# A change to a kernel

A Trainium2 kernel in Tile. Each change is traced through the code before it is run; then its result is given, and at the end why.

## The inputs

From the reference program:

~~~python
kernel_name = 'mk_gps_d1_gnn_r8_a1f707'
~~~

The reference program's inputs, by name, type and shape:

~~~text
x: float32 [1250, 512]
src: int32 [40000]
dst: int32 [40000]
edge_attr_20: float32 [40000, 20]
edge_attr_3: float32 [40000, 3]
edge_weight: float32 [40000]
L0_gnn_W_in2f_s: float32 [128, 128]
L0_gnn_W_in2f_v: float32 [128, 128]
L0_gnn_Wf1: float32 [20, 128]
L0_gnn_bf1: float32 [128]
L0_gnn_Wf2: float32 [128, 768]
L0_gnn_bf2: float32 [768]
L0_gnn_W1_s: float32 [256, 128]
L0_gnn_W1_v: float32 [256, 128]
L0_gnn_W2_s: float32 [128, 128]
L0_gnn_W2_v: float32 [128, 128]
L0_mix_Wq: float32 [512, 512]
L0_mix_bq: float32 [512]
L0_mix_Wk: float32 [512, 512]
L0_mix_bk: float32 [512]
L0_mix_Wv: float32 [512, 512]
L0_mix_bv: float32 [512]
L0_mix_Wo: float32 [512, 512]
L0_mix_bo: float32 [512]
L0_mix_gamma: float32 [512]
L0_mix_beta: float32 [512]
L0_ffn_router_w: float32 [8, 512]
L0_ffn_w_gate: float32 [8, 512, 1024]
L0_ffn_w_up: float32 [8, 512, 1024]
L0_ffn_w_down: float32 [8, 1024, 512]
~~~

## The kernel

This version passes the check below. Parts that the changes do not touch are left out, as marked.

~~~python
import math
from contextlib import ExitStack
import concourse.bass as bass
import concourse.tile as tile
from concourse import mybir
from concourse.masks import make_identity
from concourse.ap import dram_disjoint_views
from concourse._compat import with_exitstack
F32 = mybir.dt.float32
F32R = mybir.dt.float32r
BF16 = mybir.dt.bfloat16
F16 = mybir.dt.float16
I32 = mybir.dt.int32
AF = mybir.ActivationFunctionType
OP = mybir.AluOpType
AX = mybir.AxisListType
PSUM = bass.MemoryType.PSUM
DRAM = bass.MemoryType.DRAM
P = 128
N = 1250
D = 512
C = 128
E = 40000
NT = (N + P - 1) // P
NCH = (E + P - 1) // P
GC = 4
GL = 8
LE = GL * P
NG = (E + LE - 1) // LE
WN = 42
R1 = N + P
OV = 6 * P
RO = 3 * R1
RS = 39 * P
MW = 8 * 128 + 16
RBF = 20
NH = 8
NE = 8
HID = 1024
NB = 3
SB = NT
NS = NE * SB
LN_EPS = 1e-5
# ... lines 44 to 46 left out
BIG = 1.0e30
NPIECES = [(0, 512), (512, 1024), (1024, N)]
def rows(t):
    return min(P, N - t * P)
@with_exitstack
def gps_layer(ctx: ExitStack, tc: tile.TileContext, a, out):
    nc = tc.nc
    V, S, T, G = nc.vector, nc.scalar, nc.tensor, nc.gpsimd
    consts = ctx.enter_context(tc.tile_pool(name="consts", bufs=1))
    dram = ctx.enter_context(tc.tile_pool(name="dram", bufs=1, space=DRAM))
    def row_bcast(pool, name, width):
        t = pool.tile([P, width], F32, name=name + "_b")
        nc.sync.dma_start(t, bass.AP(tensor=a[name].tensor, offset=a[name].offset,
                                     ap=[[0, P], [1, width]]))
        return t
    x = consts.tile([P, NT, D], F32, name="x")
    S.preload_act_table_set("natural_log_exp_and_others")
    ident = consts.tile([P, P], F32, name="ident")
    make_identity(nc, ident)
    jp = consts.tile([P, P], I32, name="jp")
    G.iota(jp, pattern=[[1, P]], base=0, channel_multiplier=-1)
    lower = consts.tile([P, P], F32, name="lower")
    V.tensor_scalar(lower, jp, 0.0, None, op0=OP.is_lt)
    trash_i = consts.tile([P, 1], I32, name="trash_i")
    G.iota(trash_i, pattern=[[0, 1]], base=N, channel_multiplier=1)
    trash = consts.tile([P, 1], F32, name="trash")
    V.tensor_copy(trash, trash_i)
    place = consts.tile([P, 1], F32, name="place")
    V.tensor_scalar(place, trash, -float(N), None, op0=OP.add)
    one = consts.tile([P, 1], F32, name="one")
    V.memset(one, 1.0)
    trash1 = consts.tile([P, 1], F32, name="trash1")
    V.tensor_scalar(trash1, trash, 1.0, None, op0=OP.add)
    num_i = consts.tile([P, P], I32, name="num_i")
    G.iota(num_i, pattern=[[1, P]], base=0, channel_multiplier=0)
    num = consts.tile([P, P], F32, name="num")
    V.tensor_copy(num, num_i)
    before = consts.tile([P, P], BF16, name="before")
    V.tensor_scalar(before, jp, 0.0, None, op0=OP.is_gt)
    ones_b = consts.tile([P, P], BF16, name="ones_b")
    V.memset(ones_b, 1.0)
    first_i = consts.tile([P, NE], I32, name="first_i")
    G.iota(first_i, pattern=[[SB * P, NE]], base=0, channel_multiplier=0)
    first_slot = consts.tile([P, NE], F32, name="first_slot")
    V.tensor_copy(first_slot, first_i)
    e_i = consts.tile([P, NE], I32, name="e_i")
    G.iota(e_i, pattern=[[-1, NE]], base=NE, channel_multiplier=0)
    e_rank = consts.tile([P, NE], F32, name="e_rank")
    V.tensor_copy(e_rank, e_i)
    zd = dram.tile([N, D], F32, name="zd")
    table = dram.tile([N, D], F32, name="table")
    tab3 = dram.tile([3, N, D], BF16, name="tab3")
    sums = dram.tile([RS, MW], F32, name="sums")
    sum_views = dram_disjoint_views(sums, 3)
    f_hi = dram.tile([RBF, NCH * P], F32, name="f_hi")
    f_lo = dram.tile([RBF, NCH * P], F32, name="f_lo")
    rel_d = dram.tile([NG, LE], BF16, name="rel_d")
    to_d = dram.tile([P, NCH], F16, name="to_d")
    yb_d = dram.tile([9, NCH * P], BF16, name="yb_d")
    def rsqrt(pool, r, v, width, n=P):
        y = pool.tile([P, width], F32, name="rs_y")
        S.activation(y[:n], v, AF.Ln)
        S.activation(y[:n], y[:n], AF.Exp, scale=-0.5)
        h = pool.tile([P, width], F32, name="rs_h")
        V.tensor_mul(h[:n], y[:n], y[:n])
        V.tensor_mul(h[:n], h[:n], v)
        V.tensor_scalar(h[:n], h[:n], -0.5, 1.5, op0=OP.mult, op1=OP.add)
        V.tensor_mul(r, y[:n], h[:n])
    def norm_stats(pool, src):
        mv = pool.tile([P, NT, 2], F32, name="mv")
        V.memset(mv, 1.0)
        for t in range(NT):
            n = rows(t)
            st = pool.tile([P, 6], F32, name="bnst", bufs=3)
            V.bn_stats(st[:n], src[:n, t, :])
            V.bn_aggr(mv[:n, t, :], st[:n])
        ve = pool.tile([P, NT], F32, name="ve")
        V.tensor_scalar(ve, mv[:, :, 1], LN_EPS, None, op0=OP.add)
        r = pool.tile([P, NT], F32, name="rstd")
        rsqrt(pool, r, ve, NT)
        return mv, r
    def normed(dst, src, mv, r, t):
        n = rows(t)
        V.tensor_scalar(dst, src, mv[:n, t, 0:1], r[:n, t:t + 1],
                        op0=OP.subtract, op1=OP.mult)
    def softplus_shifted(pool, dst, src, n, w, bias=None, scale=1.0):
        b = 0.0 if bias is None else bias
        u = pool.tile([P, w], F32, name="sp_u")
# ... lines 135 to 137 left out
        r = pool.tile([P, w], F32, name="sp_r")
# ... lines 139 to 145 left out
    epool = ep.enter_context(tc.tile_pool(name="epool", bufs=1))
    ry0 = epool.tile([P, NCH], F32, name="ry0")
    yc = epool.tile([P, NCH, 3], F32, name="yc")
    to_f = epool.tile([P, NCH], F32, name="to_f")
    row_i = epool.tile([P, NCH], I32, name="row_i")
    jb_i = epool.tile([1, NG], I32, name="jb_i")
    bad_i = epool.tile([1, 1], I32, name="bad_i")
    p2s = ExitStack()
    k2 = {}
    def edge_constants():
        p2 = p2s.enter_context(tc.tile_pool(name="p2", bufs=1, side="right"))
        k2['w1r'] = w1r = p2.tile([96, C], F32, name="w1r")
# ... lines 158 to 165 left out
        k2['w1s'] = w1s = p2.tile([96, C], F32R, name="w1s")
# ... lines 167 to 169 left out
        for k in range(3):
            st = p2.tile([96, LE], F32R, name=f"st{k}")
# ... lines 172 to 174 left out
        k2['w2r'] = w2r = p2.tile([P, 4 * C], F32, name="w2r")
# ... lines 176 to 178 left out
        k2['w2s'] = w2s = p2.tile([P, 2, 4 * C], F32R, name="w2s")
# ... lines 180 to 182 left out
        k2['b2r'] = b2r = p2.tile([64, 4 * C], F32, name="b2r")
# ... lines 184 to 188 left out
        k2['b2s'] = b2s = p2.tile([64, 4 * C], F32R, name="b2s")
        V.tensor_copy(b2s, b2r)
        V.tensor_sub(b2s[32:64], b2r[32:64], b2s[32:64].bitcast(F32))
        k2['half'] = half = p2.tile([P, 1], F32, name="half")
        V.memset(half, 0.5)
        wn_i = p2.tile([P, 1], I32, name="wn_i")
        k2['win_no'] = win_no = p2.tile([P, 1], F32, name="win_no")
# ... lines 196 to 199 left out
        sel_f = p2.tile([9, 3, WN], F32, name="sel_f")
        k2['sel'] = sel = p2.tile([9, 3, WN], BF16, name="sel")
# ... lines 202 to 206 left out
    ones_r = epool.tile([P, P], F32R, name="ones_r")
    PASSES = ((1, 0), (0, 1), (0, 0))
    with tc.tile_pool(name="p1", bufs=1) as p1, \
            tc.tile_pool(name="p1w", bufs=2) as p1w, \
            tc.tile_pool(name="ptw", bufs=2) as ptw, \
            tc.tile_pool(name="ps1", bufs=3, space=PSUM) as ps1, \
            tc.tile_pool(name="ps1k", bufs=2, space=PSUM) as ps1k, \
            tc.tile_pool(name="ps1c", bufs=1, space=PSUM) as ps1c, \
            ExitStack() as top, ExitStack() as kvx, \
            tc.manual_schedule():
        tc.keep_in_program_order(S.preload_act_table_set("natural_log_exp_and_others"))
        ps1kv = kvx.enter_context(tc.tile_pool(name="ps1kv", bufs=1, space=PSUM))
        gamma_b, beta_b = (p1.tile([P, D], F32, name=k + "_b") for k in ("gamma", "beta"))
        kvo = p1.tile([P, 2, 4, D], F32R, name="kvo")
        ksum = p1.tile([P, 4, 2], F32, name="ksum")
        bias_r = p1.tile([P, 2, D], F32R, name="bias_r")
        w_in = p1.tile([P, 2, 2, C], F32R, name="w_in")
        wk, wv = (p1.tile([P, 2, 4, D], F32R, name=k) for k in ("wk", "wv"))
        kv = p1.tile([P, 4, P], F32, name="kv")
        nil = p1.tile([1, 2 * (P + 2)], F32R, name="nil")
        vts = [p1.tile([P, 4, P + 2], F32, name=f"vt{k}") for k in range(2)]
        pkv = [ps1kv.tile([P, 2, P + 2], F32, name=f"pkv{k}") for k in range(2)]
        bad = p1.tile([P, 2], F32, name="bad")
        ZW = MW // 8
        zero = p1.tile([P, ZW], F32, name="zero")
        def zero_sums(k):
            nc.sync.dma_start(
                sums[k * P:(k + 1) * P, :].rearrange("p (j c) -> p j c", j=8),
                zero[:, None, :].to_broadcast([P, 8, ZW]))
        def start():
            to_i = p1.tile([P, 2, NCH], I32, name="to_i")
            nc.sync.dma_start(to_i[:, 1], a["to_n"])
            nc.sync.dma_start(to_i[:, 0], a["to_pc"])
            to_h = p1.tile([P, NCH], F16, name="to_h")
# ... lines 241 to 249 left out
            for k in range(2):
                T.matmul(pkv[k].rearrange("p j c -> p (j c)"), nil[:, :P], nil,
                         start=True, stop=False)
        def product(ps, n, lhs, rhs, b):
            h = slice(64 * (b // 2), 64 * (b // 2) + 64)
            T.matmul(ps[:n], ones_r[h, :n], bias_r[h, b % 2, :], start=True, stop=False)
            k = 0
            for l, r_ in PASSES:
                for j in range(4):
                    k += 1
                    T.matmul(ps[:n], lhs[:, l, j, :n], rhs[:, r_, j, :], start=False, stop=(k == 12))
        def blocks(k):
            if k == "Wo":
                return [a[k][j * P:(j + 1) * P, :] for j in range(4)]
            v = a[k][C:D, :].rearrange("(c i) f -> i c f", i=3)
            return [a[k][0:C, :]] + [v[i] for i in range(3)]
        def split_weights(parts, eng):
            raws = {}
            todo = [(dst, j, src) for dst, k in parts for j, src in enumerate(blocks(k))]
            for i in range(0, len(todo) + 2, 2):
                for k in (i, i + 1):
                    if k < len(todo):
                        raws[k] = p1w.tile([P, D], F32, name="w_raw", bufs=4)
# ... lines 273 to 280 left out
        def by_two(steps):
            for _ in steps:
                next(steps, None)
                yield
        def small_weights():
            w_raw = p1w.tile([P, 2, C], F32, name="w_in_raw", bufs=1)
            nc.sync.dma_start(w_raw[:, 0, :], a["W_in2f_s"])
            nc.sync.dma_start(w_raw[:, 1, :], a["W_in2f_v"])
            pb = top.enter_context(tc.tile_pool(name="pb", bufs=1, side="right"))
            b_raw = pb.tile([P, 2, D], F32, name="b_raw")
            G.memset(b_raw, 0.0)
            for b, k in enumerate(("bk", "bv", "bq", "bo")):
                for o in (0, 32):
                    o += 64 * (b // 2)
                    nc.sync.dma_start(b_raw[o:o + 1, b % 2, :],
                                      a[k].rearrange("(o d) -> o d", o=1))
            ones = pb.tile([P, P], F32, name="ones")
            V.memset(ones, 1.0)
            V.tensor_copy(ones_r, ones)
            yield
            yield
            S.copy(w_in[:, 0], w_raw)
            G.tensor_sub(w_in[:, 1], w_raw, w_in[:, 0].bitcast(F32))
            G.tensor_copy(bias_r, b_raw)
            for o in (32, 96):
                G.tensor_sub(bias_r[o:o + 32], b_raw[o:o + 32], bias_r[o:o + 32].bitcast(F32))
            top.close()
            yield
            for w, k in ((gamma_b, "gamma"), (beta_b, "beta")):
                nc.sync.dma_start(w, bass.AP(tensor=a[k].tensor, offset=a[k].offset,
                                             ap=[[0, P], [1, D]]))
            yield
            yield from by_two(directions())
            yield from features()
        def norm_steps(src, dst, n, k):
            bn = p1w.tile([P, 6], F32, name=k + "bn")
            mv1 = p1w.tile([P, 2], F32, name=k + "mv")
            V.bn_stats(bn[:n], src)
            V.bn_aggr(mv1[:n], bn[:n])
            ve, r1, y, h = (p1w.tile([P, 1], F32, name=k + v) for v in ("ve", "r1", "y", "h"))
            V.tensor_scalar(ve[:n], mv1[:n, 1:2], LN_EPS, None, op0=OP.add)
            S.activation(y[:n], ve[:n], AF.Ln)
            S.activation(y[:n], y[:n], AF.Exp, scale=-0.5)
            yield
            V.tensor_mul(h[:n], y[:n], y[:n])
            V.tensor_mul(h[:n], h[:n], ve[:n])
            V.tensor_scalar(h[:n], h[:n], -0.5, 1.5, op0=OP.mult, op1=OP.add)
            V.tensor_mul(r1[:n], y[:n], h[:n])
            V.tensor_scalar(dst, src, mv1[:n, 0:1], r1[:n], op0=OP.subtract, op1=OP.mult)
            yield
        def load_x(t):
            xin = p1w.tile([P, D], F32, name="xin", bufs=3)
            nc.sync.dma_start(xin[:rows(t)], a["x"][t * P:t * P + rows(t), :])
            return xin
        def by_feature(t, got):
            n = rows(t)
            zT = p1w.tile([P, 2, 4, P], F32R, name="zT", bufs=4)
            ps = ps1.tile([P, 4, P], F32, name="ps")
# ... lines 339 to 346 left out
            yield
            got.append(zT)
        def elu1(dst, ps, n):
            e = p1w.tile([P, D], F32, name="elu_e")
            S.activation(e[:n], ps[:n], AF.Exp)
            yield
            V.tensor_scalar(e[:n], e[:n], 1.0, None, op0=OP.min)
            V.scalar_tensor_tensor(dst, ps[:n], 0.0, e[:n], op0=OP.max, op1=OP.add)
            yield
        def node(t):
# ... lines 357 to 359 left out
            yield
            yield from norm_steps(xin[:n], x[:n, t, :], n, "x")
            got = []
            yield from by_feature(t, got)
            zT, = got
            pk = ps1k.tile([P, D], F32, name="pk")
            product(pk, n, zT, wk, 0)
            yield
            pv = ps1k.tile([P, D], F32, name="pk")
            product(pv, n, zT, wv, 1)
            kb = p1w.tile([P, D], F32, name="kb", bufs=4)
            yield from elu1(kb[:n], pk, n)
            vt = vts[t % 2]
            S.copy(vt[:n, :, :P], pv[:n].rearrange("p (j c) -> p j c", j=4))
            pt = ps1.tile([P, 4, C], F32, name="ps")
# ... lines 375 to 382 left out
            tb = p1w.tile([P, D], F32, name="tb")
# ... lines 384 to 387 left out
            for l in range(3):
                t3 = p1w.tile([P, D], BF16, name="t3", bufs=3)
# ... lines 390 to 395 left out
        def values_out():
# ... lines 397 to 403 left out
            for j in range(2):
                ws.append(p1w.tile([P, D], F32, name="w_raw", bufs=4))
                nc.sync.dma_start(ws[j], blocks("Wo")[j])
            yield
            pkt = ps1.tile([P, 4, P], F32, name="ps")
# ... lines 409 to 411 left out
            kvt = p1.tile([P, 4, P], F32, name="kvt")
            S.copy(kvt, pkt)
            yield
            for j in range(4):
                po = ps1.tile([P, D], F32, name="ps")
# ... lines 417 to 419 left out
                if j < 2:
                    ws.append(p1w.tile([P, D], F32, name="w_raw", bufs=4))
# ... lines 422 to 425 left out
        def queries(t):
# ... lines 427 to 430 left out
            pq = ps1k.tile([P, D], F32, name="pk")
            product(pq, n, zT, wq, 2)
            yield
            qf = p1w.tile([P, D], F32, name="kb", bufs=4)
# ... lines 435 to 438 left out
            def transposed():
                pt = psq.tile([P, 4, P], F32, name="pt")
                for j in range(4):
                    T.transpose(pt[:, j, :n], qf[:n, j * P:(j + 1) * P], ident[:n, :n])
                return pt
            pt = transposed()
            yield
            qT = p1w.tile([P, 4, P], F32, name="qT")
            S.copy(qT[:, :, :n], pt[:, :, :n])
            yield
            pden = ps1.tile([P, NH], F32, name="ps")
# ... lines 450 to 453 left out
            den = p1w.tile([P, NH], F32, name="den")
# ... lines 455 to 461 left out
            qT = p1w.tile([P, 2, 4, P], F32R, name="zT", bufs=4)
# ... lines 463 to 467 left out
            po = ps1k.tile([P, D], F32, name="pk")
            product(po, n, qT, kvo, 3)
            yield
            y = p1w.tile([P, D], F32, name="tb")
# ... lines 472 to 479 left out
        pos = p1.tile([P, 2], F16, name="pos")
        cnt = p1.tile([P, NCH, 4], F32, name="cnt")
        CB = P // 2
        pcs = ps1c.tile([P, 2, CB, 4], F32, name="pcs")
        QC = 10
        ids_of, eqs = {}, {}
        def counted(k):
            for j0, j1, lo, hi in ((0, 2, 0, NCH), (2, 3, 0, NCH - 1), (3, 4, 2, NCH)):
                u0, u1 = max(lo, k * CB), min(hi, (k + 1) * CB)
                S.copy(cnt[:, u0:u1, j0:j1], pcs[:, k % 2, u0 - k * CB:u1 - k * CB, j0:j1])
        def load_ids(q):
            lo, hi = max(q - 1, 0), min(q + QC + 2, NCH)
            ids = ptw.tile([P, (QC + 3) * P], F16, name="ids", bufs=3)
            nc.sync.dma_start(ids[:, :(hi - lo) * P],
                              bass.AP(tensor=to_d.tensor, offset=to_d.offset + lo * P,
                                      ap=[[0, P], [1, (hi - lo) * P]]))
            ids_of[q] = ids
        def compare(d):
            q = d // QC * QC
            lo = max(q - 1, 0)
            a0, a1 = max(d - 1, 0), min(d + 3, NCH)
            eq = ptw.tile([P, 4, P], F16, name="eq", bufs=2 * EQ)
            V.tensor_scalar(eq[:, :a1 - a0, :].rearrange("p c e -> p (c e)"),
                            ids_of[q][:, (a0 - lo) * P:(a1 - lo) * P],
                            to_f[:, d:d + 1], None, op0=OP.is_equal)
            eqs[d] = eq
            if d % QC == QC - 1 and d + 1 + 2 * QC < NCH:
                load_ids(d + 1 + 2 * QC)
        def count(d):
            eq, a0 = eqs.pop(d), max(d - 1, 0)
            for c, k in ((d, 0), (d - 1, 2), (d + 2, 3)):
                if 0 <= c < NCH:
                    w = 2 if k == 0 else 1
                    T.matmul(pcs[:, c // CB % 2, c % CB, k:k + w], eq[:, c - a0, :], pos[:, :w],
                             start=True, stop=True)
            if d % CB == 1 and d > CB:
                counted(d // CB - 1)
# ... lines 517 to 541 left out
        def targets():
            pt_ = top.enter_context(tc.tile_pool(name="pt", bufs=1, side="right"))
            own_i = pt_.tile([P, 2, NCH], I32, name="own_i")
            nc.sync.dma_start(own_i, bass.AP(tensor=a["base"].tensor, offset=a["base"].offset,
                                             ap=[[0, P], [1, 2 * NCH]]))
            two = pt_.tile([P, NCH], F32, name="two")
            V.tensor_scalar(two, cnt[:, :, 1], -0.5, place, op0=OP.mult, op1=OP.add)
            V.tensor_scalar(two, two, 0.0, None, op0=OP.is_gt)
            near = pt_.tile([P, NCH], F32, name="near")
# ... lines 551 to 557 left out
            many = pt_.tile([P, NCH], BF16, name="many")
            V.scalar_tensor_tensor(many, cnt[:, :, 0], 2.5, near, op0=OP.is_gt, op1=OP.add)
            pm = ps1.tile([P, NCH], F32, name="ps")
            T.matmul(pm, before, many, start=True, stop=True)
            pt = ps1.tile([P, NCH], F32, name="ps")
            T.matmul(pt, ones_b, many, start=True, stop=True)
            yield
            run = [pt_.tile([P, NCH], F32, name=f"run{k}") for k in range(2)]
            V.tensor_copy(run[0], pt)
            k, d = 0, 1
            while d < NCH:
                V.tensor_copy(run[1 - k][:, :d], run[k][:, :d])
                V.tensor_add(run[1 - k][:, d:], run[k][:, d:], run[k][:, :NCH - d])
                k, d = 1 - k, 2 * d
                yield
            slot = pt_.tile([P, NCH], F32, name="slot")
# ... lines 574 to 576 left out
            mx = pt_.tile([P, 1], F32, name="mx")
            V.tensor_scalar(mx, run[k][:, NCH - 1:], OV + 0.5, None, op0=OP.is_gt)
            bsum = pt_.tile([P, 1], F32, name="bsum")
            V.tensor_add(bsum, bad[:, 0:1], bad[:, 1:2])
            V.tensor_add(bsum, bsum, mx)
            bb = pt_.tile([P, 1], BF16, name="bb")
            V.tensor_copy(bb, bsum)
            pb = ps1.tile([P, 1], F32, name="ps")
            T.matmul(pb, ones_b, bb, start=True, stop=True)
            yield
            V.tensor_copy(bad_i, pb[0:1, :])
            own = pt_.tile([P, NCH], F32, name="own")
            base = pt_.tile([P, 2, NCH], F32, name="base")
# ... lines 590 to 606 left out
            yield
            top.close()
            yield from edge_constants()
        def directions():
            pd = top.enter_context(tc.tile_pool(name="pd", bufs=1, side="right"))
            wt = pd.tile([P, NCH], F32, name="wt")
# ... lines 613 to 618 left out
            for k in ("r_pc", "r_n"):
                r3 = pd.tile([P, NCH, 3], F32, name="r3")
                yb = pd.tile([P, 3, NCH], F32, name="yb")
# ... lines 622 to 628 left out
                ss = pd.tile([P, NCH], F32, name="ss")
                V.tensor_reduce(ss, sq, AX.X, OP.add)
                yield
                ir = pd.tile([P, NCH], F32, name="ir")
                rsqrt(pd, ir, ss, NCH)
                yield
                irb = ir[:, :, None].to_broadcast([P, NCH, 3])
                if k == "r_pc":
                    V.scalar_tensor_tensor(yc, r3, Y1 / Y0, irb, op0=OP.mult, op1=OP.mult)
                    yield
                    yield
                    continue
                V.scalar_tensor_tensor(yb.rearrange("p i c -> p c i"), r3,
                                       Y1 / Y0 / math.sqrt(3.0), irb, op0=OP.mult, op1=OP.mult)
                yield
                for l in range(3):
                    y3 = pd.tile([P, 3, NCH], BF16, name="y3", bufs=2)
# ... lines 646 to 651 left out
                    yield
            top.close()
            pd = top.enter_context(tc.tile_pool(name="pd", bufs=1, side="right"))
            fg_i = pd.tile([NG, LE], I32, name="fg_i")
# ... lines 656 to 659 left out
            fg = pd.tile([NG, LE], F32, name="fg")
            V.tensor_copy(fg, fg_i)
            yield
            jb = pd.tile([NG, 1], F32, name="jb")
# ... lines 664 to 667 left out
            rel = pd.tile([NG, LE], BF16, name="rel")
# ... lines 669 to 682 left out
            jb_r = p1.tile([1, NG], I32, name="jb_r")
            nc.sync.dma_start(jb_r, a["from_g"][:, 0:1].rearrange("g o -> o g"))
            yield
            jb_f = p1.tile([1, NG], F32, name="jb_f")
# ... lines 687 to 691 left out
            yield
            top.close()
        FP = 10
        FW = RBF * NCH // FP
        flat = [d.rearrange("k e -> (k e)").rearrange("(p w) -> p w", p=P)
                for d in (a["fT"], f_hi[:, :], f_lo[:, :])]
        def features():
            pfp = top.enter_context(tc.tile_pool(name="pf", bufs=3, side="right"))
            fs = {}
            for q in range(FP + 2):
                if q < FP:
                    fs[q] = [pfp.tile([P, FW], F32 if k == "fr" else F32R, name=k)
                             for k in ("fr", "fh", "fl")]
                    nc.sync.dma_start(fs[q][0], flat[0][:, q * FW:(q + 1) * FW])
                if 1 <= q <= FP:
                    fr, fh, fl = fs[q - 1]
                    S.copy(fh, fr)
                    G.tensor_sub(fl, fr, fh.bitcast(F32))
                if q >= 2:
                    cols = slice((q - 2) * FW, (q - 1) * FW)
                    nc.sync.dma_start(flat[1][:, cols], fs[q - 2][1].bitcast(F32))
                    nc.sync.dma_start(flat[2][:, cols], fs[q - 2][2].bitcast(F32))
                yield
            top.close()
            ready.append(True)
        EQ, ZF, ZS = 6, 1, 50
        R0 = 1
        jobs = []
        start()
        attending, ready = [], []
        def advance():
            done = [j for j in jobs if next(j, j) is j]
            for j in done:
                jobs.remove(j)
        zeros = iter(range(RS // P))
        at_round = [0]
        def rounds(k):
            for _ in range(k):
                advance()
                at_round[0] += 1
                if at_round[0] > ZF and (at_round[0] % 2 == 0 or at_round[0] > ZS):
                    z = next(zeros, None)
                    if z is not None:
                        zero_sums(z)
        jobs += [node(0), small_weights(), split_weights([(wk, "Wk"), (wv, "Wv")], V)]
        rounds(3)
        jobs += [node(1)]
        rounds(3)
        jobs.append(same_targets())
        for t in range(2, NT):
            jobs.insert(t, node(t))
            rounds(3)
        rounds(6)
        wq = p1.tile([P, 2, 4, D], F32R, name="wk")
        jobs.append(split_weights([(wq, "Wq")], G))
        rounds(6)
        jobs.append(values_out())
        rounds(2)
        with tc.tile_pool(name="psq", bufs=2, space=PSUM) as psq:
            for t in range(NT):
                jobs.append(queries(t))
                rounds(3)
                if t == 2:
                    attending.append(True)
            while jobs:
                rounds(1)
            for z in zeros:
# ... lines 759 to 761 left out
    with p2s, tc.tile_pool(name="ps2", bufs=2, space=PSUM) as ps2:
        p2x = ExitStack()
        p2w = p2x.enter_context(tc.tile_pool(name="p2w", bufs=2))
# ... lines 765 to 767 left out
        def load_group(g):
# ... lines 769 to 773 left out
            rb = p2w.tile([W3, LE], BF16, name="rb", bufs=3)
            nc.sync.dma_start(rb[:, :w], bass.AP(tensor=rel_d.tensor, offset=rel_d.offset + lo,
                                                 ap=[[0, W3], [1, w]]))
            yr = p2w.tile([9, LE], BF16, name="yr", bufs=3)
            nc.sync.dma_start(yr[:, :w], yb_d[:, lo:lo + w])
            j = nc.values_load(jb_i[0:1, g:g + 1], engines=[mybir.EngineType.SP],
                               min_val=0, max_val=N - WN,
                               skip_runtime_bounds_check_because="it is clamped to that above")
            t3 = p2w.tile([W3, D], BF16, name="t3", bufs=3)
            tv = p2w.tile([W3, C], F32, name="tv", bufs=3)
# ... lines 784 to 788 left out
        def hots_start(g):
            _, rb, _, _, _ = groups[g]
            w = min(LE, NCH * P - g * LE)
            ha = p2w.tile([W3, LE], BF16, name="ha")
            V.tensor_scalar(ha[:, :w], rb[:, :w], win_no[:W3], None, op0=OP.is_equal)
            hb = p2w.tile([W3, LE], F32, name="hb")
            hots[g] = (ha, hb)
        def half_w(hg):
            return min(GC * P, NCH * P - hg * GC * P)
        def hots_y(hg):
            g, o = hg // 2, (hg % 2) * GC * P
            w = half_w(hg)
            ha, hb = hots[g]
            yr = groups[g][2]
            py = ps2.tile([P, GC * P], F32, name="ph", bufs=1)
            T.matmul(py[:W3, :w], sel.rearrange("k i n -> k (i n)"), yr[:, o:o + w],
                     start=True, stop=True)
            pyb[hg] = py
        def hots_b(hg):
            g, o = hg // 2, (hg % 2) * GC * P
            w = half_w(hg)
            ha, hb = hots[g]
            V.tensor_mul(hb[:, o:o + w], ha[:, o:o + w], pyb.pop(hg)[:W3, :w])
        def hidden_units(hg):
            st, o = groups[hg // 2][0], (hg % 2) * GC * P
            w = half_w(hg)
            ph = ps2.tile([P, GC * P], F32, name="ph", bufs=1)
            T.matmul(ph[:, :w], w1s, st[:, o:o + w], start=True, stop=True)
            u = p2w.tile([P, GC * P], F32, name="u")
            S.activation(u[:, :w], ph[:, :w], AF.Abs)
            yield
            h = p2w.tile([P, GC * P], F32, name="h")
            V.tensor_scalar(h[:, :w], ph[:, :w], 0.0, None, op0=OP.max)
            S.activation(u[:, :w], u[:, :w], AF.Exp, scale=-1.0)
            yield
            S.activation(u[:, :w], u[:, :w], AF.Ln, bias=half, scale=0.5)
            yield
            G.tensor_add(h[:, :w], h[:, :w], u[:, :w])
            yield
            yield
            hs = p2w.tile([P, 2, GC * P], F32R, name="hs", bufs=4)
            S.copy(hs[:, 0, :w], h[:, :w])
            yield
            V.tensor_sub(hs[:, 1, :w], h[:, :w], hs[:, 0, :w].bitcast(F32))
            hidden[hg] = hs
        def products(c):
            hg, k = divmod(c, GC)
            g = hg // 2
            cols = slice(k * P, (k + 1) * P)
            eo = slice((c % GL) * P, (c % GL + 1) * P)
            pw = ps2.tile([P, 4, C], F32, name="pw")
            hs = hidden[hg]
            pwf = pw.rearrange("p j f -> p (j f)")
            T.matmul(pwf, ones_r[0:64], b2s, start=True, stop=False)
            for x_, y_ in ((1, 0), (0, 1), (0, 0)):
                T.matmul(pwf, hs[:, x_, cols], w2s[:, y_], start=False, stop=(x_ + y_ == 0))
            filt[c] = pw
            pg = ps2.tile([P, 4, C], F32, name="pg")
            _, _, _, t3, tv = groups[g]
            ha, hb = hots[g]
            T.matmul(pg.rearrange("p j f -> p (j f)"), ha[:, eo], t3, start=True, stop=True)
            took[c] = pg
        def dots(hg, k):
            c = hg * GC + k
            if c >= NCH:
                return
            if k == 0:
                dotp[hg] = ps2.tile([P, GC, C], F32, name="pd")
            eo = slice((c % GL) * P, (c % GL + 1) * P)
            T.matmul(dotp[hg][:, k, :], hots[hg // 2][1][:, eo], groups[hg // 2][4],
                     start=True, stop=True)
        scaled, whole = {}, {}
        def scale(c):
            w = p2w.tile([P, 4, C], F32, name="w", bufs=3)
            S.activation(w, filt.pop(c), AF.Copy, scale=ry0[:, c:c + 1])
            scaled[c] = w
        def messages(c):
            w, pg, pd = scaled.pop(c), took.pop(c), dotp[c // GC]
            m = p2w.tile([P, 9 * C + 16], F32, name="m", bufs=5)
            mb = m[:, :9 * C].rearrange("p (j f) -> p j f", j=9)
            G.tensor_copy(m[:, 9 * C:], to_f[:, c:c + 1].to_broadcast([P, 16]))
            V.tensor_mul(mb[:, 0:2, :], pg[:, 0:1, :].to_broadcast([P, 2, C]), w[:, 0:2, :])
            V.tensor_mul(mb[:, 6:9, :], pg[:, 1:4, :], w[:, 3:4, :].to_broadcast([P, 3, C]))
            V.tensor_mul(mb[:, 2, :], pd[:, c % GC, :], w[:, 2, :])
            V.tensor_scalar(mb[:, 3, :], mb[:, 0, :], yc[:, c, 0:1], None, op0=OP.mult)
            whole[c] = m
        def added(c):
            m = whole.pop(c)
            mb = m[:, :9 * C].rearrange("p (j f) -> p j f", j=9)
            for i in (1, 2):
                S.activation(mb[:, 3 + i, :], mb[:, 0, :], AF.Copy, scale=yc[:, c, i:i + 1])
            G.indirect_dma_start(
                out=sum_views[c % 3][:, :],
                out_offset=bass.IndirectOffsetOnAxis(ap=row_i[:, c:c + 1], axis=0),
                in_=m[:, C:], in_offset=None, compute_op=OP.add)
        NHG = (NCH + GC - 1) // GC
        with tc.manual_schedule():
# ... lines 886 to 893 left out
            for hg in range(3):
                for _ in hidden_units(hg):
                    pass
# ... lines 897 to 901 left out
            for c in range(NCH):
# ... lines 903 to 912 left out
                if k == 0 and hg + 3 < NHG:
                    running.append(hidden_units(hg + 3))
                running = [r for r in running if next(r, r) is not r]
                if k == 0 and hg % 2 == 0 and hg // 2 + 1 < NG:
                    hots_start(hg // 2 + 1)
# ... lines 918 to 921 left out
            added(NCH - 1)
        p2x.close()
        pl = p2x.enter_context(tc.tile_pool(name="pl", bufs=2))
        def add_first(o, idc, k, dst):
            px = ps2.tile([P, P], F32, name="ph", bufs=1)
            idb = pl.tile([P, P], F32, name="idb")
            V.tensor_copy(idb, idc.to_broadcast([P, P]))
            T.transpose(px, idb, ident)
            same = pl.tile([P, P], F32, name="same")
            V.tensor_scalar(same, px, idc, None, op0=OP.is_equal)
            scr = pl.tile([P, P], F32, name="scr")
            cn = pl.tile([P, 1], F32, name="cn")
            V.scalar_tensor_tensor(scr, px, idc, lower, op0=OP.is_equal, op1=OP.mult, accum_out=cn)
            off = pl.tile([P, 1], F32, name="off")
            V.tensor_sub(off, trash, idc)
            V.scalar_tensor_tensor(off, cn, 0.5, off, op0=OP.is_gt, op1=OP.mult)
            ri = pl.tile([P, 1], I32, name="ri")
            V.scalar_tensor_tensor(ri, off, float(k * R1), idc, op0=OP.add, op1=OP.add)
            acc = pl.tile([P, MW], F32, name="acc")
            V.memset(acc[:, 8 * C:], 0.0)
            for hf in range(2):
                pa = ps2.tile([P, 4 * C], F32, name="pw")
                T.matmul(pa, same, o[:, hf * 512:(hf + 1) * 512], start=True, stop=True)
                S.copy(acc[:, hf * 512:(hf + 1) * 512], pa)
            G.indirect_dma_start(out=dst[:, :],
                                 out_offset=bass.IndirectOffsetOnAxis(ap=ri[:, 0:1], axis=0),
                                 in_=acc, in_offset=None, compute_op=OP.add)
        with tc.manual_schedule():
            late = []
            for b in range(OV // P):
                o = pl.tile([P, MW], F32, name="o", bufs=OV // P)
                nc.sync.dma_start(o, sums[RO + b * P:RO + (b + 1) * P, :])
                late.append(o)
            for b, o in enumerate(late):
                idc = pl.tile([P, 1], F32, name="idc")
# ... lines 957 to 959 left out
        with tc.If(bad_v > 0):
            zs = pl.tile([P, MW], F32, name="zs")
            V.memset(zs, 0.0)
            nc.sync.dma_start(sums[:, :].rearrange("(t p) c -> p t c", p=P),
                              zs[:, None, :].to_broadcast([P, RS // P, MW]))
            fr = pl.tile([RBF + 1, P], F32, name="fr_s")
            V.memset(fr, 1.0)
            one_r = pl.tile([1, P], F32, name="one_s")
            V.memset(one_r, 1.0)
            with tc.For_i(0, NCH, 1) as c:
                nc.sync.dma_start(fr[:RBF, :], a["fT"][:, bass.ds(c * P, P)])
                fi = pl.tile([P, 1], I32, name="fi_s")
                nc.sync.dma_start(fi, a["from_g"].rearrange("g e -> (g e)")[bass.ds(c * P, P)]
                                  .rearrange("(p o) -> p o", o=1))
                yk, rk, tk = (pl.tile([P, w], F32, name=f"{k}_s")
# ... lines 975 to 978 left out
                ph = ps2.tile([P, P], F32, name="ph", bufs=1)
                T.matmul(ph, w1r[:RBF + 1, :], fr, start=True, stop=True)
                u, h = (pl.tile([P, P], F32, name=f"{k}_s") for k in ("u", "h"))
# ... lines 982 to 985 left out
                pw = ps2.tile([P, 4, C], F32, name="pw")
                T.matmul(pw.rearrange("p j f -> p (j f)"), h, w2r, start=True, stop=False)
                T.matmul(pw.rearrange("p j f -> p (j f)"), one_r, b2r[0:1], start=False, stop=True)
                w = pl.tile([P, 4, C], F32, name="w_s")
                S.activation(w, pw, AF.Copy, scale=rk)
                g = pl.tile([P, 4, C], F32, name="g_s")
# ... lines 992 to 994 left out
                m = pl.tile([P, 9, C], F32, name="m_s")
                dot = pl.tile([P, C], F32, name="dot_s")
# ... lines 997 to 1009 left out
    with tc.tile_pool(name="p3", bufs=1) as p3, \
            tc.tile_pool(name="p3w", bufs=2) as p3w, \
            tc.tile_pool(name="ps3", bufs=8, space=PSUM) as ps3:
        w1 = p3.tile([P, 2, 2, C], F32, name="w1")
        nc.sync.dma_start(w1[:, 0], a["W1_s"].rearrange("(f k) c -> f k c", k=2))
        nc.sync.dma_start(w1[:, 1], a["W1_v"].rearrange("(f k) c -> f k c", k=2))
        w2 = p3.tile([P, 2, C], F32, name="w2")
# ... lines 1017 to 1019 left out
        for t in range(NT):
            n = rows(t)
            ld = [p3w.tile([P, 8, C], F32, name=f"s{k}") for k in range(3)]
# ... lines 1023 to 1028 left out
            sT = p3w.tile([P, 8, P], F32, name="sT")
            for hf in range(2):
                pt = ps3.tile([P, 4, P], F32, name="ps")
# ... lines 1032 to 1034 left out
            p1t = ps3.tile([P, 4, P], F32, name="ps")
# ... lines 1036 to 1040 left out
            h = p3w.tile([P, 4, P], F32, name="h")
            softplus_shifted(p3w, h[:, 0, :n], p1t[:, 0, :n], n, P, scale=i1)()
            V.tensor_scalar(h[:, 1:4, :n], p1t[:, 1:4, :n], i1, None, op0=OP.mult)
            po = ps3.tile([P, 4, C], F32, name="ps")
# ... lines 1045 to 1050 left out
    with tc.tile_pool(name="p4", bufs=1) as p4, \
            tc.tile_pool(name="p4w", bufs=2) as p4w, \
            tc.tile_pool(name="ps4", bufs=8, space=PSUM) as ps4:
        spare = p4.tile([P, D], F32, name="spare")
        V.memset(spare, 0.0)
        nc.sync.dma_start(out[N:N + P, :], spare)
        rw = p4.tile([P, 4, NE], F32, name="rw")
        nc.sync.dma_start(rw, a["rwT"].rearrange("(j p) e -> p j e", p=P))
        lg = p4.tile([P, NT, NE], F32, name="lg")
        V.memset(lg, 0.0)
        mv, r = norm_stats(p4w, x)
        for t in range(NT):
            n = rows(t)
            z = p4w.tile([P, D], F32, name="z")
# ... lines 1065 to 1067 left out
            pt = ps4.tile([P, 4, P], F32, name="ps")
            for j in range(4):
                T.transpose(pt[:, j, :n], z[:n, j * P:(j + 1) * P], ident[:n, :n])
            zT = p4w.tile([P, 4, P], F32, name="zT")
            S.copy(zT[:, :, :n], pt[:, :, :n])
            pl = ps4.tile([P, NE], F32, name="ps")
# ... lines 1074 to 1079 left out
        dmy_i = p4.tile([P, NT], I32, name="dmy_i")
        G.iota(dmy_i, pattern=[[P, NT]], base=1, channel_multiplier=1)
        tok = p4.tile([P, NT], F32, name="tok")
        V.tensor_copy(tok, dmy_i)
        valid = p4.tile([P, NT], F32, name="valid")
        V.tensor_scalar(valid, tok, float(N), None, op0=OP.is_le)
        oh = p4.tile([P, 2, NT, NE], F32, name="oh")
        def best(l, k):
            top = p4.tile([P, NT], F32, name=f"top{k}")
            V.tensor_reduce(top, l, AX.X, OP.max)
            eq = p4.tile(shape, F32, name=f"eq{k}")
            V.tensor_tensor(eq, l, top[:, :, None].to_broadcast(shape), OP.is_equal)
            V.tensor_mul(eq, eq, rank)
            first = p4.tile([P, NT], F32, name=f"first{k}")
            V.tensor_reduce(first, eq, AX.X, OP.max)
            V.tensor_tensor(oh[:, k], rank, first[:, :, None].to_broadcast(shape), OP.is_equal)
            return top
        top1 = best(lg, 0)
        lg2 = p4.tile(shape, F32, name="lg2")
        V.scalar_tensor_tensor(lg2, oh[:, 0], -BIG, lg, op0=OP.mult, op1=OP.add)
        top2 = best(lg2, 1)
        gate = p4.tile([P, 2, NT], F32, name="gate")
# ... lines 1102 to 1108 left out
        mb = p4.tile([P, NT + 1, NE], BF16, name="mb")
        V.memset(mb, 0.0)
        V.tensor_add(mb[:, :NT], oh[:, 0], oh[:, 1])
        pos = ps4.tile([P, NT + 1, NE], F32, name="ps")
        T.matmul(pos, before, mb, start=True, stop=False)
# ... lines 1114 to 1117 left out
        slots = p4.tile(shape, F32, name="slots")
        V.tensor_add(slots, pos[:, :NT], first_slot[:, None, :].to_broadcast(shape))
        cnt = p4.tile([1, NE], F32, name="cnt")
        V.tensor_copy(cnt, pos[0:1, NT, :])
        V.tensor_mul(oh, oh, slots[:, None].to_broadcast([P, 2, NT, NE]))
        slot = p4.tile([P, 2, NT], F32, name="slot")
        V.tensor_reduce(slot, oh, AX.X, OP.add)
        si = p4.tile([P, 2, NT], I32, name="si")
        V.tensor_copy(si, slot)
        ri = p4.tile([P, 2, NT], I32, name="ri")
        V.tensor_scalar(ri, si, P - 1, None, op0=OP.bitwise_and)
        V.tensor_scalar(si, si, 7, None, op0=OP.arith_shift_right)
        row = p4.tile([P, 2, NT], F32, name="row")
        blk = p4.tile([P, 2, NT], F32, name="blk")
        V.tensor_copy(row, ri)
        V.tensor_copy(blk, si)
        idv = p4.tile([P, NT], F32, name="idv")
        V.tensor_mul(idv, tok, valid)
        with tc.tile_pool(name="p4t", bufs=1) as p4t:
            at_row = p4t.tile([P, 2 * NT, P], F32, name="at_row")
            at_blk = p4t.tile([P, 2, NT, NS], F32, name="at_blk")
            id_blk = p4t.tile([P, 2 * NT, NS], F32, name="id_blk")
# ... lines 1140 to 1151 left out
            pid = ps4.tile([P, NS], F32, name="ps")
            for i in range(2 * NT):
                T.matmul(pid, at_row[:, i, :], id_blk[:, i, :], start=(i == 0), stop=(i == 2 * NT - 1))
            pwt = ps4.tile([P, NS], F32, name="ps")
# ... lines 1156 to 1158 left out
        wts = p4.tile([P, NS], F32, name="wts")
        V.tensor_copy(wts, pwt)
        ids = p4.tile([P, NS], F32, name="ids")
        V.tensor_copy(ids, pid)
        idg = p4.tile([P, NS], I32, name="idg")
        V.tensor_scalar(idg, ids, -1.0, 0.0, op0=OP.add, op1=OP.max)
        off = p4.tile([P, NS], F32, name="off")
        V.tensor_scalar(off, ids, 0.0, trash1, op0=OP.is_equal, op1=OP.mult)
        ida = p4.tile([P, NS], I32, name="ida")
        V.scalar_tensor_tensor(ida, ids, -1.0, off, op0=OP.add, op1=OP.add)
        def gather_rows(dst, idx):
            G.indirect_dma_start(out=dst, out_offset=None, in_=zd[:, :],
                                 in_offset=bass.IndirectOffsetOnAxis(ap=idx, axis=0))
        def add_rows(src, idx):
            G.indirect_dma_start(out=out, out_offset=bass.IndirectOffsetOnAxis(ap=idx, axis=0),
                                 in_=src, in_offset=None, compute_op=OP.add)
        with tc.tile_pool(name="p5w", bufs=10) as p5w, \
                tc.tile_pool(name="p5r", bufs=3) as p5r, \
                tc.tile_pool(name="p5", bufs=1) as p5, \
                tc.tile_pool(name="p5x", bufs=2) as p5x:
            def piece(src):
                raw = p5r.tile([P, src.shape[1] * src.shape[2]], F32, name="raw")
                nc.sync.dma_start(raw.rearrange("p (j f) -> p j f", j=src.shape[1]), src)
                hl = p5w.tile([P, 2, raw.shape[1]], F32R, name="hl")
                S.copy(hl[:, 0], raw)
                V.tensor_sub(hl[:, 1], raw, hl[:, 0].bitcast(F32))
                return hl.rearrange("p h (j f) -> p h j f", j=src.shape[1])
            PASSES = ((1, 0), (0, 1), (0, 0))
            CAP = NB * P
            for e in range(NE):
                xT = p5x.tile([P, 2, 4, CAP], F32R, name="xT")
                for b in range(NB):
                    s = e * SB + b
                    xg = p4w.tile([P, D], F32, name="xg", bufs=4)
                    gather_rows(xg, idg[:, s:s + 1])
                    pt = ps4.tile([P, 4, P], F32, name="ps")
# ... lines 1195 to 1199 left out
                act = p5.tile([P, 2, 8, CAP], F32R, name="act")
                for c in range(4):
# ... lines 1202 to 1204 left out
                    for h in range(2):
                        q = 2 * c + h
                        hs = slice(h * P, (h + 1) * P)
                        pg, pu = (ps4.tile([P, 512], F32, name="ps") for _ in range(2))
# ... lines 1209 to 1215 left out
                        sl = p4w.tile([P, CAP], F32, name="sl")
# ... lines 1217 to 1222 left out
                for b in range(NB):
                    s = e * SB + b
                    cols = slice(b * P, (b + 1) * P)
                    py = ps4.tile([P, D], F32, name="ps")
# ... lines 1227 to 1232 left out
                    y = p4w.tile([P, D], F32, name="y", bufs=3)
                    S.activation(y, py, AF.Copy, scale=wts[:, s:s + 1])
                    add_rows(y, ida[:, s:s + 1])
        nbf = p4.tile([1, NE], F32, name="nbf")
        nbi = p4.tile([1, NE + 1], I32, name="nbi")
# ... lines 1238 to 1241 left out
        mx = p4.tile([1, 1], F32, name="mx")
# ... lines 1243 to 1245 left out
        with tc.If(most > NB), tc.tile_pool(name="p6", bufs=1) as p6:
            for e in range(NE):
                nb = nc.values_load(nbi[0:1, e:e + 1], min_val=0, max_val=SB)
                with tc.For_i(NB, nb, 1) as b:
                    wg, wu = (p6.tile([P, 4, HID], F32, name=k) for k in ("wg", "wu"))
                    wd = p6.tile([P, 8, D], F32, name="wd")
                    for w, k in ((wg, "w_gate"), (wu, "w_up"), (wd, "w_down")):
                        nc.sync.dma_start(w, a[k][e].rearrange("(j p) f -> p j f", p=P))
                    gi, ai = (p6.tile([P, 1], I32, name=k) for k in ("gi", "ai"))
                    wt = p6.tile([P, 1], F32, name="wt1")
                    for d, s in ((gi, idg), (ai, ida), (wt, wts)):
                        V.tensor_copy(d, s[:, bass.ds(b + e * SB, 1)])
                    xg = p6.tile([P, D], F32, name="xg")
                    gather_rows(xg, gi[:, 0:1])
                    pt = ps4.tile([P, 4, P], F32, name="ps")
                    for j in range(4):
                        T.transpose(pt[:, j, :], xg[:, j * P:(j + 1) * P], ident)
                    xT = p6.tile([P, 4, P], F32, name="xT")
                    S.copy(xT, pt)
                    act = p6.tile([P, 8, P], F32, name="act")
                    for q in range(8):
                        hs = slice(q * P, (q + 1) * P)
                        pg, pu = (ps4.tile([P, P], F32, name="ps") for _ in range(2))
# ... lines 1269 to 1273 left out
                    py = ps4.tile([P, D], F32, name="ps")
                    for q in range(8):
                        T.matmul(py, act[:, q, :], wd[:, q, :], start=(q == 0), stop=(q == 7))
                    y = p6.tile([P, D], F32, name="y")
                    V.tensor_scalar(y, py, wt, None, op0=OP.mult)
                    add_rows(y, ai[:, 0:1])
def kernel(**inputs):
# ... lines 1281 to 1284 left out
    def by_chunk(v, fill):
        v = v.reshape(E, -1)
        padded = np.full((NCH * P, v.shape[1]), fill, v.dtype)
        padded[:E] = v
        return np.ascontiguousarray(
            padded.reshape(NCH, P, v.shape[1]).transpose(1, 0, 2)).reshape(P, -1)
    def in_order(v, n, fill):
        v = v.reshape(E, -1)
        padded = np.full((n, v.shape[1]), fill, v.dtype)
        padded[:E] = v
        return padded
# ... lines 1296 to 1326 left out
    a = {k[3:]: nc.dram_tensor(k, v.shape, mybir.dt.from_np(v.dtype), kind="ExternalInput").ap()
         for k, v in arrays.items()}
    out = nc.dram_tensor("out", (N + P, D), F32, kind="ExternalOutput").ap()
# ... lines 1330 to 1334 left out
~~~

## The check

Each version is built for the chip and then run in the instruction-level simulator with its race detector on. The run must end, and the outputs must be finite and agree with the reference within bounds. A version can fail by a data race, a semaphore race, a deadlock, NaN or inf, wrong values, a read of memory that it has not written, or a refusal by the build. The simulator fills memory that was never written with NaN and refuses most reads of bytes that still belong to an earlier tile. Tile gives a tile its slot at its first write; tiles of one tag take their slots in the order in which the code first writes them, while other ready work may be reordered; a deadlock over slots is found when the kernel is built.

## Change 1, to the kernel above

~~~diff
--- before.py
+++ after.py
@@ -278,10 +278,6 @@
                         raw = raws.pop(k)
                         S.copy(dst[:, 0, j, :], raw)
                         eng.tensor_sub(dst[:, 1, j, :], raw, dst[:, 0, j, :].bitcast(F32))
-        def by_two(steps):
-            for _ in steps:
-                next(steps, None)
-                yield
         def small_weights():
             w_raw = p1w.tile([P, 2, C], F32, name="w_in_raw", bufs=1)
             nc.sync.dma_start(w_raw[:, 0, :], a["W_in2f_s"])
@@ -310,8 +306,14 @@
                 nc.sync.dma_start(w, bass.AP(tensor=a[k].tensor, offset=a[k].offset,
                                              ap=[[0, P], [1, D]]))
             yield
-            yield from by_two(directions())
-            yield from features()
+            with tc.tile_pool(name="pf", bufs=2, side="right") as pf:
+                feats = features(pf)
+                for _ in directions():
+                    next(feats, None)
+                    yield
+                for _ in feats:
+                    yield
+            ready.append(True)
         def norm_steps(src, dst, n, k):
             bn = p1w.tile([P, 6], F32, name=k + "bn")
             mv1 = p1w.tile([P, 2], F32, name=k + "mv")
@@ -629,10 +631,9 @@
                 ss = pd.tile([P, NCH], F32, name="ss")
                 V.tensor_reduce(ss, sq, AX.X, OP.add)
                 yield
-                ir = pd.tile([P, NCH], F32, name="ir")
-                rsqrt(pd, ir, ss, NCH)
-                yield
-                irb = ir[:, :, None].to_broadcast([P, NCH, 3])
+                rsqrt(pd, ss, ss, NCH)
+                yield
+                irb = ss[:, :, None].to_broadcast([P, NCH, 3])
                 if k == "r_pc":
                     V.scalar_tensor_tensor(yc, r3, Y1 / Y0, irb, op0=OP.mult, op1=OP.mult)
                     yield
@@ -691,12 +692,11 @@
             V.tensor_copy(jb_i, jb_f)
             yield
             top.close()
-        FP = 10
+        FP = 20
         FW = RBF * NCH // FP
         flat = [d.rearrange("k e -> (k e)").rearrange("(p w) -> p w", p=P)
                 for d in (a["fT"], f_hi[:, :], f_lo[:, :])]
-        def features():
-            pfp = top.enter_context(tc.tile_pool(name="pf", bufs=3, side="right"))
+        def features(pfp):
             fs = {}
             for q in range(FP + 2):
                 if q < FP:
@@ -712,8 +712,6 @@
                     nc.sync.dma_start(flat[1][:, cols], fs[q - 2][1].bitcast(F32))
                     nc.sync.dma_start(flat[2][:, cols], fs[q - 2][2].bitcast(F32))
                 yield
-            top.close()
-            ready.append(True)
         EQ, ZF, ZS = 6, 1, 50
         R0 = 1
         jobs = []
@@ -891,9 +889,9 @@
             for hg in range(2):
                 hots_y(hg)
                 hots_b(hg)
-            for hg in range(3):
-                for _ in hidden_units(hg):
-                    pass
+            first = [hidden_units(hg) for hg in range(3)]
+            while first:
+                first = [f for f in first if next(f, f) is not f]
             for k in range(GC):
                 dots(0, k)
             products(0)
~~~

### Trace

1. The diff, hunk by hunk.
   - `by_two` is removed. `small_weights` now opens pool `pf` (bufs=2, right side), advances `features(pf)` once per step of `directions()`, drains the rest, then appends to `ready`.
   - In `directions`, tile `ir` goes, and `rsqrt(pd, ss, ss, NCH)` works in place on `ss`.
   - `FP` goes from 10 to 20, which changes `FW`. `features` takes its pool as an argument and no longer closes `top` or appends to `ready`.
   - In the edge phase, the first three `hidden_units` generators run round-robin instead of one after another. This touches PSUM tag `ph` (bufs=1) and SBUF tags `u` and `h` (bufs=2, the default of `p2w`) and `hs` (bufs=4).

2. Shapes in `features`. NCH = ceil(40000/128) = 313. `RBF * NCH` is 6260, so FW = 6260/20 = 313 exactly. The last piece, q=19, covers columns 5947 to 6260, and the flat view is 20·313·128/128 = 6260 wide. Every column is loaded, split and stored once, in bounds.

3. Are two buffers enough where three stood? At q=0 `fr0` is loaded. At q=1 `fr1` is loaded and `fr0` is split into `fh0`, `fl0`. At q=2 `fr2` takes the slot of `fr0`, whose readers `S.copy(fh, fr)` and `G.tensor_sub` were issued at q=1; `fr1` is split into the second `fh`/`fl` slots, and `fh0`, `fl0` are stored. At q=3 the split of `fr2` writes the slots of `fh0`, `fl0`, whose stores were issued at q=2. A slot is taken at the first write, so `fh` made at q claims nothing until q+1. At q=21 only the stores of piece 19 remain. Every slot wait looks back at an instruction already issued; two buffers suffice.

4. Pool nesting. `pb` is closed by `top.close()` before `pf` opens. `directions` opens `pd` through `top` above `pf`, closes it, opens a second `pd` and closes that at its end. `pf` exits after `for _ in feats`, so the right side unwinds last in, first out. `ready` is appended after `pf` closes. The line in `same_targets` that would consult it is left out; the printed order still puts the append after both jobs.

5. In-place `rsqrt`. With r = v = `ss`, the reads of `v` are `S.activation(y[:n], v, AF.Ln)` and `V.tensor_mul(h[:n], h[:n], v)`. The only write is the final `V.tensor_mul(r, y[:n], h[:n])`, after both reads. `irb` then broadcasts the finished `ss`. The values match the old `ir`, and Tile tracks the dependency on that tile.

6. Space on the right side. The printed tiles in 32-byte units give consts 23840, `epool` 8320, `p1` 77856, `p1w` 55744, `ptw` 22272: 188032 bytes. The Trainium skill's SBUF page gives about 208 KiB usable, about 212,800 bytes, leaving about 24,800.
   - Printed `pd` tiles: `wt` 1280, `r3` 3776, `yb` 3776, `ss` 1280, `rs_y` and `rs_h` 2560, two `y3` 3776: 16448. `pf` adds six tiles of 1280: 7680. The sum is 24128.
   - The storage of `sq` is in left-out lines of `directions`, as are other possible tiles, so the total cannot be fully formed. The printed lines fit, with about 670 bytes over; no refusal follows from them.

7. The edge prologue, first trip of the new loop. `next` on three generators runs each to its first `yield`:
   - hg0: `T.matmul(ph...)`, `S.activation(u..., AF.Abs)`.
   - hg1: the same, with a new `ph` and `u`.
   - hg2: the same.
   The second trip issues, per generator, `V.tensor_scalar(h..., ph...)` and `S.activation(u..., AF.Exp, scale=-1.0)`. The third issues `AF.Ln`, and the fourth `G.tensor_add(h, h, u)`.

8. Does `ph` with one buffer hold up? The matmul of hg1 needs the bank hg0 used, and the last reader of that bank is hg0's max on VectorE, issued in trip two. Taken by queues alone, VectorE could still run that max once hg0's matmul is done, so `ph` by itself need not close a cycle across engines. If slots are granted strictly in traced order, it already stalls here.

9. Does `u` with two buffers hold up? u0 takes slot 0, u1 slot 1, and u2 needs slot 0 again. The write of u2 is hg2's `AF.Abs`, the third ScalarE instruction of trip one. The last reader of u0 is `G.tensor_add(h[:, :w], h[:, :w], u[:, :w])` of hg0 in trip four, which needs hg0's `AF.Ln` of trip three, preceded by its `AF.Exp` of trip two. ScalarE order in the code is Abs0, Abs1, Abs2, Exp0, Exp1, Exp2, Ln0. Abs2 waits for the add, the add waits for Ln0, and Ln0 stands behind Abs2 on the same engine. The Trainium skill's PSUM page describes the ScalarE queue as strict FIFO, so nothing passes the waiting Abs2.

10. Could a scheduler move Exp0 and Ln0 ahead of Abs2? The loop sits under `with tc.manual_schedule():`, and the staged generators there lay out the issue order by hand. Program order per engine is the reading that fits, though its definition is not printed. With free reordering the cycle would dissolve; that is the remaining doubt.

11. Tag `h` shows the same shape on VectorE. h2 is first written by max2 in trip two and needs the slot of h0. The last reader of h0 is `V.tensor_sub(hs[:, 1, :w], h..., hs...)` of hg0 in trip seven, behind max2 on VectorE. That is a second cycle.

12. Comparison with the old prologue and the steady loop. Formerly each generator finished before the next began, so one `u` and one `h` were live. In the chunk loop a generator starts every GC = 4 chunks and ends on its seventh call: hg3 starts at c=0 and ends at c=6, hg4 starts at c=4, hg5 at c=8. At most two are live, which is what two buffers serve. The new prologue holds three. `hs` has four slots and needs three here, so it is not at fault.

13. Weighing. The feature pipeline, pool order and in-place `rsqrt` close, and the space sum shows no printed overflow. The prologue asks for a third `u` and a third `h` while both earlier ones still have uses queued behind the request on the same engine. In program order that cycle does not depend on timing. The forecast is a deadlock over slots, found at build.

Verdict before the run: it deadlocks (chance of passing: 12 in 100).

### Result

The version deadlocked.

~~~text
DeadlockException: Deadlock detected!
Tile u_4203 (needed by I-4204, InstActivation from kernel.py::816) is waiting for a slot of tag 'u' (without tag= or offset=, a tile's tag is its name) of pool 'p2w' (bufs=2); all of that tag's slots are held by u_4195, u_4199.
Tile t3_4466 (needed by I-4468, InstDMACopy from kernel.py::783) is waiting for a slot of tag 't3' (without tag= or offset=, a tile's tag is its name) of pool 'p2w' (bufs=3); all of that tag's slots are held by t3_4158, t3_4176, t3_4253.
Tile raw_14069 (needed by I-14070, InstDMACopy from kernel.py::1179) is waiting for a slot of tag 'raw' (without tag= or offset=, a tile's tag is its name) of pool 'p5r' (bufs=3); all of that tag's slots are held by raw_13992, raw_13997, raw_14064.
If the tiles on a line above must be live at the same time, raise bufs= for their tag or give some of them another tag.
  line 1328, in kernel: with tile.TileContext(nc) as tc:
~~~

## Trying a fix

Step 9 of the trace found this fault: u_4203 is the third `u`, written by hg2's `AF.Abs` (I-4204), while u_4195 and u_4199 hold both slots. Step 11's `h` needs the same cure. At most two units may be live, which costs no space.

~~~diff
--- before.py
+++ after.py
@@ -890,7 +890,9 @@
                 hots_y(hg)
                 hots_b(hg)
-            first = [hidden_units(hg) for hg in range(3)]
+            first = [hidden_units(hg) for hg in range(2)]
             while first:
                 first = [f for f in first if next(f, f) is not f]
+            for _ in hidden_units(2):
+                pass
             for k in range(GC):
                 dots(0, k)
~~~

Two units run round-robin and fill both slots of `u` and `h`; the third starts after both finish, when every use of those slots is already issued. `hs` holds three of four. For `ph`, the second matmul waits only for the first unit's max, which no queue blocks. No space is added. The `t3` and `raw` lines look like followers. The remaining risk is a fault hidden in the feature pipeline, such as the tight right side. Chance of passing: 82 in 100.

The patched version passed the check.

The run confirms that the slot cycle is gone and that the build completes; the patched version was not run on a chip. The patch cures the fault and gives up one overlap: hg2 no longer steps with hg0 and hg1. The forecast's "waits only for the first unit's max" is false, since hg0's `AF.Abs` also reads `ph`. No run tested the feature pipeline alone. No other printed place needs mending.

## Why change 1 failed

Rule (message plus code): a tag's tile beyond its bufs waits for a release. If, under a manual schedule, that release depends on an instruction placed behind the waiting writer on the same engine, neither can go, and the build finds the cycle.

Before the change each generator of the prologue ran to its end before the next began, so one `u` and one `h` were live at a time.

On a chip. The build stops while the instructions are being ordered, so no program exists and nothing reaches a chip.

The trace in hindsight. Step 9 decided it. Recounted: seven calls per generator, the Pool add on the fourth, the subtraction on the seventh; 188032 + 24128 bytes leaves about 670 of the about 212,800 usable.

Step 10's doubt about reordering is settled by the deadlock. Step 8's conditional stall on `ph` does not occur: the patched version still interleaves two generators over one `ph` buffer, and it builds. Step 6 rested on left-out lines (`sq`); the patched version, with the same pools, builds.

Step 11's second cycle over `h` follows from the printed lines but is not named in the message; the patched version does not have it, since at most two `h` are live.

To carry over. When generators that ran one after another are interleaved under a manual schedule, count how many tiles of each tag are live at once. If that exceeds bufs, check whether any access that must finish before the slot is released depends, through data or through the order of any engine's queue, on the waiting writer. The case here is a reader that needs an instruction placed behind that writer on the same engine.
